# A change to a kernel

A Trainium2 kernel in raw Bass. Each change is traced through the code before it is run; then its result is given, and at the end why.

## The inputs

From the reference program:

~~~python
kernel_name = 'mk_sandwich_d1_jaxref_r8_69c598'
~~~

The reference program's inputs, by name, type and shape:

~~~text
L0_attn_x: float32 [1, 1024, 256]
L0_attn_W_dkv: float32 [256, 128]
L0_attn_W_dq: float32 [256, 128]
L0_attn_W_kr: float32 [256, 64]
L0_attn_W_qc: float32 [16, 128, 64]
L0_attn_W_qr: float32 [16, 128, 64]
L0_attn_W_uk: float32 [16, 128, 64]
L0_attn_W_uv: float32 [16, 128, 16]
L0_attn_W_o: float32 [256, 256]
L0_ffn_gate_W_packed: int32 [2048, 128]
L0_ffn_gate_scales: float32 [2048, 8]
L0_ffn_up_W_packed: int32 [2048, 128]
L0_ffn_up_scales: float32 [2048, 8]
L0_ffn_down_W_packed: int32 [256, 1024]
L0_ffn_down_scales: float32 [256, 64]
~~~

## The kernel

This version passes the check below. Parts that the changes do not touch are left out, as marked.

~~~python
import math
from contextlib import ExitStack
import numpy as np
import concourse.bass as bass
from concourse import mybir
F32 = mybir.dt.float32
F16 = mybir.dt.float16
BF16 = mybir.dt.bfloat16
I32 = mybir.dt.int32
ALU = mybir.AluOpType
ACT = mybir.ActivationFunctionType
AX = mybir.AxisListType
RMAX = bass.bass_isa.ReduceOp.max
T, E = 1024, 256
H, DKV, DC, DR, DH = 16, 128, 64, 64, 16
F = 2048
QB = 32
NB = T // 128
NT = F // 128
HG = 4
G = H // HG
U = NB * HG
EPS = 1e-5
GC = 0.7978845608028654
G3 = 0.044715
XS = 2.0 ** 11
WS = 2.0 ** 14
FS = 2.0 ** 11
CODE = 2.0 ** 14
IS = 2.0 ** -6
MASK = -1e38
def layer_kernel(nc, x, w_dkv, w_dq, w_kr, w_qc, w_qr, w_uk, w_uv, w_o, gate_w, gate_s, up_w, up_s,
                 down_w, down_s, rope_cos, rope_sin, out):
    with ExitStack() as ctx:
        def sb(name, shape, dt=F32):
            return ctx.enter_context(nc.sbuf_tensor(name, shape, dt))
        def sem(name):
            return ctx.enter_context(nc.semaphore(name))
        X = sb("X", [128, NB, E])
        XD = sb("XD", [128, 2, T], F16)
        CK = sb("CK", [128, 2, T], F16)
        WP = sb("WP", [128, 8192], F16)
        CA = sb("CA", [128, T])
        CB = sb("CB", [128, T])
        SS = sb("SS", [128, T])
        V = sb("V", [128, NB, H, DH + 1])
        QH = sb("QH", [128, 2, HG, T], F16)
        QL = sb("QL", [128, 2, HG, T], F16)
        KH = sb("KH", [128, 2, HG, T], F16)
        KL = sb("KL", [128, 2, HG, T], F16)
        PR = sb("PR", [128, 2, T])
        PT = sb("PT", [128, 2, HG, NB, 128])
        OT = sb("OT", [128, G, T])
        STG = sb("STG", [128, 2, 3, 512])
        WO = sb("WO", [128, 2, E])
        RAW = sb("RAW", [128, 2, 512], I32)
        BITS = sb("BITS", [128, 512], I32)
        DQ = sb("DQ", [128, 2, 1024])
        ident = sb("ident", [128, 128])
        identb = sb("identb", [128, 128], BF16)
        maskb = sb("maskb", [128, 128], BF16)
        ones = sb("ones", [128, 128])
        st6 = sb("st6", [128, NB, 6])
# ... lines 64 to 66 left out
        nrm = sb("nrm", [128, 32])
        mx = sb("mx", [128, 8])
        nb = sb("nb", [128, 8])
        SG = sb("SG", [128, 3, NT * 8])
        SM = sb("SM", [128, 8, NT])
        gx = sb("gx", [128, 16])
        rc = sb("rc", [128, 2, H])
        PS = ctx.enter_context(nc.psum_tensor("PS", [128, 8, 512], F32))
        pt = PT[:, :, :, :, :].rearrange("p a h b c -> p (a h b c)")
        xT = pt[:, 0:2048].rearrange("p (k t) -> p k t", k=2)
        CKV = pt[:, 2048:3072]
        r_qc = pt[:, 3072:4096].rearrange("p (h c) -> p h c", h=H)
        r_qr = pt[:, 4096:5120].rearrange("p (h c) -> p h c", h=H)
        r_uk = pt[:, 5120:6144].rearrange("p (h c) -> p h c", h=H)
        CF = pt[:, 6144:7168]
        w_dq_s = pt[:, 7168:7424].rearrange("p (k m) -> p k m", k=2)
        w_dkv_s = pt[:, 7424:7680].rearrange("p (k m) -> p k m", k=2)
        r_kr = pt[:, 7680:7808].rearrange("p (k m) -> p k m", k=2)
        ot = OT[:, :, :].rearrange("p g t -> p (g t)")
        WQ32 = ot[:, 0:2048].rearrange("p (h c) -> p h c", h=H)
        WUK32 = ot[:, 2048:3072].rearrange("p (q c) -> p q c", q=H // 2)
        w_uv_s = ot[:, 3072:3328].rearrange("p (h c) -> p h c", h=H)
        KR2 = ot[:, 3328:3584].rearrange("p (k m) -> p k m", k=2)
        KR2S = ot[:, 3584:3840].rearrange("p (k m) -> p k m", k=2)
        XN = PR[:, :, :].rearrange("p a (b c) -> p (a b) c", c=E)
        junk = STG[:, :, :, :].rearrange("p a b c -> p (a b c)")
        WQ = WP[:, 0:4096].rearrange("p (s h c) -> p s h c", s=2, h=H)
        WSW = WP[:, 4096:6144].rearrange("p (s q c) -> p s q c", s=2, q=H // 2)
        WUK = WP[:, 6144:8192].rearrange("p (s q c) -> p s q c", s=2, q=H // 2)
        WG = [q[:, 0, :, :].rearrange("p h t -> p (h t)").rearrange("p (k n) -> p k n", k=2)
              for q in (QH, QL)]
        WU = [q[:, 0, :, :].rearrange("p h t -> p (h t)").rearrange("p (k n) -> p k n", k=2)
              for q in (KH, KL)]
        WD = [WP[:, 4096 * s:4096 * (s + 1)].rearrange("p (n h) -> p n h", n=NT) for s in range(2)]
        X2 = pt[:, 0:2048].bitcast(F16).rearrange("p (s k t) -> p s k t", s=2, k=2)
        sq = pt[:, 2048:3072].rearrange("p (a t) -> p a t", a=2)
        inn = pt[:, 3072:4096].rearrange("p (a t) -> p a t", a=2)
        hg = pt[:, 4096:5120].rearrange("p (a t) -> p a t", a=2)
        itr = pt[:, 5120:6144].rearrange("p (a t) -> p a t", a=2)
        IH = pt[:, 6144:7680].bitcast(F16).rearrange("p (a s t) -> p a s t", a=3, s=2)
        AN = PR[:, 0, :].rearrange("p (a c) -> p a c", a=4)
        YB = PR[:, 1, :].rearrange("p (a c) -> p a c", a=4)
        AT = STG[:, 0, :, :].rearrange("p a c -> p (a c)")[:, 0:1024].rearrange(
            "p (a k t) -> p a k t", a=4, k=2)
        XN2 = STG[:, 1, :, :].rearrange("p a c -> p (a c)")[:, 0:1024].rearrange(
            "p (a c) -> p a c", a=4)
        NF, NR = nrm[:, 0:6], nrm[:, 8:14]
        DEN, rD, ESC, NESC, CEPS = (nrm[:, i:i + 1] for i in (16, 17, 18, 19, 20))
        f_dq, f_dkv, f_kr, f_q, f_uk, f_uv = (nrm[:, i:i + 1] for i in range(21, 27))
        tmp1, tmp2, tmp3 = (nrm[:, i:i + 1] for i in (27, 28, 29))
        GM, UM, GI, UI, K3, KT, KI = (SM[:, i, :] for i in range(7))
        ld_x, ld_w, ld_h, ld_rope, ld_wo, ld_s = (sem(s) for s in (
            "ld_x", "ld_w", "ld_h", "ld_rope", "ld_wo", "ld_s"))
        ld_raw = [sem("ld_raw0"), sem("ld_raw1")]
# ... lines 121 to 140 left out
        s_mx = sem("s_mx")
        s_ex = sem("s_ex")
        s_tp = sem("s_tp")
        s_te = sem("s_te")
        s_pv = sem("s_pv")
# ... lines 146 to 159 left out
        t_e = sem("t_e")
        t_st = sem("t_st")
        t_pw = sem("t_pw")
        t_y = sem("t_y")
        t_x = sem("t_x")
        t_xn = sem("t_xn")
        t_hi = sem("t_hi")
        t_lo = sem("t_lo")
        m_g, m_u, m_d = sem("m_g"), sem("m_u"), sem("m_d")
        m_sq, m_in, m_th, m_h, m_it, m_hi, m_lo = (sem(s) for s in (
            "m_sq", "m_in", "m_th", "m_h", "m_it", "m_hi", "m_lo"))
        s_out = sem("s_out")
        def bank(b, w=512):
            return PS[:, b, 0:w]
        def width(sb_):
            return (sb_ + 1) * 128
        def nbanks(i):
            return i // HG // 4 + 1
        def banks_before(n):
            g, i = divmod(n, U)
            return g * sum(nbanks(k) for k in range(U)) + sum(nbanks(k) for k in range(i))
        QJOBS = [(pr, hf, kind) for pr in range(HG // 2) for hf in range(2) for kind in "SABK"]
        CHUNKS = [(m, c) for m in range(2) for c in range(4)] + [(2, c) for c in range(4)]
        WJOBS = [(m, c, k) for m, c in CHUNKS for k in range(2)]
        job_at = [j * 3 // 2 for j in range(16)]
        wjob_at = [4 + j for j in range(24)]
        def aux_index(g, j):
            return 16 * g + j
        block = ctx.enter_context(nc.Block())
        @block.sync
        def _(sp):
            sp.dma_start(X[:, :, :], x.rearrange("o (b p) e -> p (o b) e", p=128)).then_inc(ld_x, 16)
            sp.dma_start(w_dq_s, w_dq.rearrange("(k p) m -> p k m", p=128)).then_inc(ld_w, 16)
            sp.dma_start(w_dkv_s, w_dkv.rearrange("(k p) m -> p k m", p=128)).then_inc(ld_w, 16)
# ... lines 194 to 211 left out
            for q, (m, c) in enumerate(CHUNKS):
                if q >= 2:
                    sp.wait_ge(s_bits, q - 1)
                if m < 2:
                    sp.dma_start(RAW[:, q % 2, :].rearrange("p (n w) -> p n w", n=4),
                                 (gw, uw)[m][:, 4 * c:4 * c + 4, :]).then_inc(ld_raw[q % 2], 16)
                else:
                    sp.dma_start(RAW[:, q % 2, :], dw[:, c // 2, 512 * (c % 2):512 * (c % 2 + 1)]
                                 ).then_inc(ld_raw[q % 2], 16)
# ... lines 221 to 226 left out
        def _(pool):
            nc.gpsimd.memset(ones[:, :], 1.0).then_inc(s_const, 1)
            nc.gpsimd.memset(powc[:, 0, :], -0.5).then_inc(s_const, 1)
            nc.gpsimd.memset(powc[:, 1, :], 0.5).then_inc(s_const, 1)
            nc.gpsimd.memset(ident[:, :], 0.0).then_inc(s_const, 1)
            nc.gpsimd.memset(identb[:, :], 0.0).then_inc(s_const, 1)
            nc.gpsimd.memset(maskb[:, :], 0.0).then_inc(s_const, 1)
            pool.wait_ge(s_const, 6)
            nc.gpsimd.affine_select(out=ident[:, :], in_=ident[:, :], compare_op=ALU.not_equal,
                                    fill=1.0, base=0, pattern=[[-1, 128]],
                                    channel_multiplier=1).then_inc(s_const, 1)
            nc.gpsimd.affine_select(out=identb[:, :], in_=identb[:, :], compare_op=ALU.not_equal,
                                    fill=1.0, base=0, pattern=[[-1, 128]],
                                    channel_multiplier=1).then_inc(s_const, 1)
            nc.gpsimd.affine_select(out=maskb[:, :], in_=maskb[:, :], compare_op=ALU.is_ge,
                                    fill=MASK, base=0, pattern=[[-1, 128]],
                                    channel_multiplier=1).then_inc(s_const, 1)
            pool.wait_ge(s_st, 1)
# ... lines 245 to 311 left out
            for s in range(NB + 3):
                if 0 <= s - 2 < NB:
# ... lines 314 to 321 left out
                    nc.gpsimd.tensor_tensor(rs[:, b:b + 1], rs[:, b:b + 1], powc[:, 0, 0:1],
                                            ALU.pow).then_inc(t_pw, 1)
            for k in range(2 * NT):
                pool.wait_ge(m_hi, k + 1)
                if k >= 3:
# ... lines 327 to 329 left out
            for b in range(NB):
# ... lines 331 to 333 left out
                pool.wait_ge(t_y, NB + b + 1)
                nc.gpsimd.tensor_tensor(X[:, b, :], X[:, b, :], YB[:, b % 4, :], ALU.add)\
                    .then_inc(t_x, 1)
        @block.scalar
        def _(act):
            act.wait_ge(ld_w, 112)
            for i, w in enumerate((w_dq_s, w_dkv_s, r_kr, r_qc, r_qr, r_uk)):
                n = w.shape[1] * w.shape[2]
                nc.scalar.activation(junk[:, 0:n].rearrange("p (a b) -> p a b", a=w.shape[1]), w,
                                     ACT.Square, accum_out=nrm[:, i:i + 1]).then_inc(s_sq, 1)
                act.wait_ge(s_sq, i + 1)
            for b in range(4):
                act.wait_ge(s_xtp, b + 1)
                hf, k = divmod(b, 2)
                nc.scalar.activation(xT[:, k, 512 * hf:512 * hf + 512], bank(b), ACT.Copy)\
                    .then_inc(s_xt, 1)
            act.wait_ge(s_wf, 2)
            nc.scalar.activation(WQ[:, 0, :, :], WQ32, ACT.Copy).then_inc(s_whi, 1)
            act.wait_ge(s_wf, 3)
            nc.scalar.activation(WUK[:, 0, :, :], WUK32, ACT.Copy).then_inc(s_whi, 1)
            for j in range(4):
                act.wait_ge(s_pj, j + 1)
                hf = j % 2
                dst = (XD, CK)[j // 2][:, 0, 512 * hf:512 * hf + 512]
                if j < 2:
                    nc.scalar.activation(dst, bank(4 + j), ACT.Copy).then_inc(s_phi, 1)
                else:
                    nc.scalar.activation(CKV[:, 512 * hf:512 * hf + 512], bank(4 + j), ACT.Copy)\
                        .then_inc(s_phi, 1)
                    nc.scalar.activation(dst, bank(4 + j), ACT.Copy).then_inc(s_phi, 1)
            def khi(g, j):
                pr, hf, _ = QJOBS[j]
                act.wait_ge(s_aux, aux_index(g, j) + 1)
                if g >= 2 and j == 3:
                    act.wait_ge(s_sc, U * (g - 1))
                for e, r in ((1, 0), (0, 64)):
                    nc.scalar.activation(KH[r:r + 64, g % 2, 2 * pr + e, 512 * hf:512 * hf + 512],
                                         PS[r:r + 64, 7, :], ACT.Copy, scale=1.0 / WS)\
                        .then_inc(s_ahi, 1)
            def whi(j):
                m, c, k = WJOBS[j]
                act.wait_ge(s_aux, 16 * G + j + 1)
                if j == 0:
                    act.wait_ge(s_sc, U * (G - 1))
                if m < 2:
                    nc.scalar.activation((WG, WU)[m][0][:, k, 512 * c:512 * c + 512], bank(7),
                                         ACT.Copy).then_inc(s_ahi, 1)
                else:
                    h, n0 = c // 2, 8 * (c % 2) + 4 * k
                    nc.scalar.activation(WD[0][:, n0:n0 + 4, 128 * h:128 * h + 128],
                                         bank(7).rearrange("p (n c) -> p n c", n=4), ACT.Copy)\
                        .then_inc(s_ahi, 1)
            def exps(n):
                i = n % U
                w = width(i // HG)
                act.wait_ge(s_nb, n + 1)
                if n >= 2:
                    act.wait_ge(s_tp, banks_before(n - 1))
                nc.scalar.activation(PR[:, n % 2, 0:w], PS[:, 2 * (n % 2):2 * (n % 2) + 2, :]
                                     .rearrange("p b c -> p (b c)")[:, 0:w], ACT.Exp,
                                     bias=nb[:, n % 8:n % 8 + 1], scale=ESC).then_inc(s_ex, 1)
            def evac(n):
                g, i = divmod(n, U)
                sb_, h = divmod(i, HG)
                u = g * NB + sb_
                if h == 0 and u >= 2:
                    act.wait_ge(s_pv, u - 1)
                for q in range(nbanks(i)):
                    act.wait_ge(s_tp, banks_before(n) + q + 1)
                    k = min(4, sb_ + 1 - 4 * q)
                    nc.scalar.activation(PT[:, u % 2, h, 4 * q:4 * q + k, :],
                                         bank(4 + (banks_before(n) + q) % 2, 128 * k)
                                         .rearrange("p (b c) -> p b c", c=128), ACT.Copy)\
                        .then_inc(s_te, 1)
            for j in (3, 7, 11, 15):
                khi(0, j)
            exps(0)
            exps(1)
            for g in range(G):
                for i in range(U):
                    n = g * U + i
                    evac(n)
                    if n + 2 < G * U:
                        exps(n + 2)
                    if g < G - 1 and i in job_at and QJOBS[job_at.index(i)][2] == "K":
                        khi(g + 1, job_at.index(i))
                    if g == G - 1 and i in wjob_at:
                        whi(wjob_at.index(i))
            for s in range(NB + 5):
                if 0 <= s - 1 < NB:
                    b = s - 1
                    act.wait_ge(t_b, b + 1)
                    nc.scalar.activation(AT[:, b % 4, :, :],
                                         bank(2 + b % 2, 256).rearrange("p (k t) -> p k t", k=2),
                                         ACT.Copy).then_inc(t_e, 1)
                if 0 <= s - 4 < NB:
                    b = s - 4
                    act.wait_ge(t_d, b + 1)
                    nc.scalar.activation(X2[:, 0, :, 128 * b:128 * b + 128],
                                         bank(6 + b % 2, 256).rearrange("p (k t) -> p k t", k=2),
                                         ACT.Copy).then_inc(t_hi, 1)
            for k in range(2 * NT):
                n = k % NT
                act.wait_ge(m_g, k + 1)
                if k >= 2:
                    act.wait_ge(m_in, k - 1)
                nc.scalar.activation(sq[:, k % 2, :], bank(k % 2), ACT.Square,
                                     scale=K3[:, n:n + 1]).then_inc(m_sq, 1)
                act.wait_ge(m_in, k + 1)
                nc.scalar.activation(inn[:, k % 2, :], inn[:, k % 2, :], ACT.Tanh,
                                     scale=KT[:, n:n + 1]).then_inc(m_th, 1)
                act.wait_ge(m_it, k + 1)
                if k >= 3:
                    act.wait_ge(m_d, k - 2)
                nc.scalar.activation(IH[:, k % 3, 0, :], itr[:, k % 2, :], ACT.Copy)\
                    .then_inc(m_hi, 1)
        @block.tensor
        def _(pe):
            def split_mm(out_, lhs, rhs, start=True, stop=True, check=True):
                nc.tensor.matmul(out_, lhs[0], rhs[0], start=start, stop=False,
                                 skip_group_check=not check)
                nc.tensor.matmul(out_, lhs[0], rhs[1], start=False, stop=False,
                                 skip_group_check=not check)
                return nc.tensor.matmul(out_, lhs[1], rhs[0], start=False, stop=stop,
                                        skip_group_check=not check)
            pe.wait_ge(s_const, 9)
            for hf in range(2):
                pe.wait_ge(s_xn, 4 * hf + 4)
                for k in range(2):
                    for b in range(4):
                        mm = nc.tensor.transpose(PS[:, 2 * hf + k, 128 * b:128 * b + 128],
                                                 XN[:, 4 * hf + b, 128 * k:128 * k + 128],
                                                 ident[:, :])
                    mm.then_inc(s_xtp, 1)
            pe.wait_ge(s_sq, 6)
# ... lines 469 to 480 left out
            for v in range(4):
                if v < 2:
                    pe.wait_ge(s_plo, v + 1)
                else:
                    pe.wait_ge(s_plo, 4)
                for a in range(2):
                    b = 2 * v + a
                    mm = nc.tensor.matmul(PS[:, 4 + v, 256 * a:256 * a + 256],
                                          CKV[:, 128 * b:128 * b + 128],
                                          w_uv_s.rearrange("p h c -> p (h c)"),
                                          start=True, stop=True)
                mm.then_inc(s_vp, 1)
            def qjob(g, j):
                pr, hf, kind = QJOBS[j]
                n = aux_index(g, j)
                if n >= 1:
                    pe.wait_ge(s_afr, n)
                q, cols = 2 * g + pr, slice(512 * hf, 512 * hf + 512)
                xd = (XD[:, 0, cols], XD[:, 1, cols])
                if kind == "S":
                    mm = split_mm(bank(7), (WSW[:, 0, q, :], WSW[:, 1, q, :]), xd)
                elif kind == "K":
                    mm = split_mm(bank(7), (WUK[:, 0, q, :], WUK[:, 1, q, :]),
                                  (CK[:, 0, cols], CK[:, 1, cols]))
                else:
                    h = 2 * q + (kind == "B")
                    mm = split_mm(bank(7), (WQ[:, 0, h, :], WQ[:, 1, h, :]), xd)
                mm.then_inc(s_aux, 1)
            def wjob(j):
                m, c, k = WJOBS[j]
                q = j // 2
                pe.wait_ge(s_afr, 16 * G + j)
                pe.wait_ge(s_deq, q + 1)
                for a in range(4):
                    if m < 2:
                        src = DQ[:, q % 2, 256 * a + 128 * k:256 * a + 128 * k + 128]
                    else:
                        src = DQ[:, q % 2, 128 * (4 * k + a):128 * (4 * k + a) + 128]
                    mm = nc.tensor.transpose(PS[:, 7, 128 * a:128 * a + 128], src, ident[:, :])
                mm.then_inc(s_aux, 1)
            def scores(n):
                g, i = divmod(n, U)
                sb_, h = divmod(i, HG)
                w = width(sb_)
                if n >= 2:
                    pe.wait_ge(s_ex, n - 1)
                if i == 0:
                    pe.wait_ge(s_qhi, 8 * (g + 1))
                    pe.wait_ge(s_qlo, 8 * (g + 1))
                    pe.wait_ge(s_afr, 16 * (g + 1))
                qs = [q[:, g % 2, h, 128 * sb_:128 * sb_ + 128] for q in (QH, QL)]
                for c in range((w + 511) // 512):
                    last = 512 * (c + 1) >= w
                    ks = [k[:, g % 2, h, 512 * c:min(w, 512 * c + 512)] for k in (KH, KL)]
                    o = PS[:, 2 * (n % 2) + c, 0:min(512, w - 512 * c)]
                    mm = split_mm(o, qs, ks, stop=not last)
                    if last:
                        mm = nc.tensor.matmul(o[:, o.shape[1] - 128:o.shape[1]], identb[:, :],
                                              maskb[:, :], start=False, stop=True)
                mm.then_inc(s_sc, 1)
            def transp(n):
                g, i = divmod(n, U)
                sb_ = i // HG
                pe.wait_ge(s_ex, n + 1)
                for q in range(nbanks(i)):
                    k = banks_before(n) + q
                    if k >= 2:
                        pe.wait_ge(s_te, k - 1)
                    for a in range(min(4, sb_ + 1 - 4 * q)):
                        b = 4 * q + a
                        mm = nc.tensor.transpose(PS[:, 4 + k % 2, 128 * a:128 * a + 128],
                                                 PR[:, n % 2, 128 * b:128 * b + 128], ident[:, :])
                    mm.then_inc(s_tp, 1)
            def pv(g, sb_):
                u = g * NB + sb_
                pe.wait_ge(s_te, banks_before(g * U + HG * sb_ + HG))
                pe.wait_ge(s_ov, u + 1)
                for b in range(sb_ + 1):
                    for h in range(HG):
                        mm = nc.tensor.matmul(PS[32 * h:32 * h + DH + 1, 6, 0:128],
                                              V[:, b, HG * g + h, :], PT[:, u % 2, h, b, :],
                                              start=(b == 0), stop=(b == sb_),
                                              tile_position=(0, 32 * h))
                mm.then_inc(s_pv, 1)
            pe.wait_ge(s_vs, 4)
            pe.wait_ge(s_plo, 6)
            pe.wait_ge(s_wlo, 2)
            pe.wait_ge(s_whi, 2)
            pe.wait_ge(s_wsw, 8)
            for j in range(16):
                qjob(0, j)
            scores(0)
            scores(1)
            for g in range(G):
                for i in range(U):
                    n = g * U + i
                    if g < G - 1 and i in job_at:
                        qjob(g + 1, job_at.index(i))
                    if g == G - 1 and i in wjob_at:
                        wjob(wjob_at.index(i))
                    transp(n)
                    if n + 2 < G * U:
                        scores(n + 2)
                    if i % HG == 0 and i > 0:
                        pv(g, i // HG - 1)
                pv(g, NB - 1)
            pe.wait_ge(ld_wo, 16)
            pe.wait_ge(s_ex, G * U)
            pe.wait_ge(s_te, banks_before(G * U))
            pe.wait_ge(s_afr, 16 * G + 24)
            pe.wait_ge(s_ov, G * NB + 1)
            for s in range(NB + 5):
                if s < NB:
                    b = s
                    if b >= 2:
                        pe.wait_ge(t_n, b - 1)
                    for g in range(G):
                        mm = nc.tensor.transpose(PS[:, b % 2, 128 * g:128 * g + 128],
                                                 OT[:, g, 128 * b:128 * b + 128], ident[:, :])
                    mm.then_inc(t_a, 1)
                if 0 <= s - 1 < NB:
# ... lines 602 to 605 left out
                    for k in range(2):
                        mm = nc.tensor.transpose(PS[:, 2 + b % 2, 128 * k:128 * k + 128],
                                                 AN[:, b % 4, 128 * k:128 * k + 128], ident[:, :])
                    mm.then_inc(t_b, 1)
                if 0 <= s - 2 < NB:
# ... lines 611 to 618 left out
                if 0 <= s - 4 < NB:
# ... lines 620 to 623 left out
                    for k in range(2):
                        mm = nc.tensor.transpose(PS[:, 6 + b % 2, 128 * k:128 * k + 128],
                                                 XN2[:, b % 4, 128 * k:128 * k + 128], ident[:, :])
                    mm.then_inc(t_d, 1)
            def down(k):
                c, n = divmod(k, NT)
                pe.wait_ge(m_hi, k + 1)
                pe.wait_ge(m_lo, k + 1)
                for a in range(4):
                    o = PS[:, 4 + 2 * c + a // 2, 256 * (a % 2):256 * (a % 2) + 256]
                    lh = [IH[:, k % 3, s, 128 * a:128 * a + 128] for s in range(2)]
                    mm = split_mm(o, lh, [WD[s][:, n, :] for s in range(2)],
                                  start=(n == 0 and a % 2 == 0), stop=(n == NT - 1), check=False)
                mm.then_inc(m_d, 1)
            pe.wait_ge(t_lo, NB)
            pe.wait_ge(t_y, NB)
            for k in range(2 * NT + 2):
                if k < 2 * NT:
                    c, n = divmod(k, NT)
                    xs = [[X2[:, s, kc, 512 * c:512 * c + 512] for s in range(2)]
                          for kc in range(2)]
                    for w, b0, done in ((WG, 0, m_g), (WU, 2, m_u)):
                        if k >= 2:
                            pe.wait_ge(m_h if b0 == 0 else m_it, k - 1)
                        for kc in range(2):
                            mm = split_mm(bank(b0 + k % 2),
# ... lines 650 to 655 left out
        def _(dve):
            chain = [0]
            def link(ins):
                chain[0] += 1
                ins.then_inc(s_v, 1)
                dve.wait_ge(s_v, chain[0])
            V_ = nc.vector
# ... lines 663 to 727 left out
            for j in range(4):
                hf = j % 2
                cols = slice(512 * hf, 512 * hf + 512)
                dve.wait_ge(s_phi, j + 1 if j < 2 else 2 + 2 * (j - 1))
                t = (XD, CK)[j // 2]
                V_.tensor_tensor(t[:, 1, cols], bank(4 + j), t[:, 0, cols], ALU.subtract)\
                    .then_inc(s_plo, 1)
            dve.wait_ge(ld_rope, 64)
            for hf in range(2):
# ... lines 737 to 746 left out
                for e in range(2):
                    r = slice(64 * e, 64 * e + 64)
                    for k, src in ((KH, hi), (KL, lo)):
                        for bf in range(2):
                            for pr in range(2):
                                i = V_.tensor_copy(k[r, bf, 2 * pr + e, cols], src[r, :])
                i.then_inc(s_plo, 1)
                dve.wait_ge(s_plo, 5 + hf)
# ... lines 755 to 761 left out
            def qwork(g, j):
                pr, hf, kind = QJOBS[j]
                n, m = aux_index(g, j), 4 * g + j // 4
                cols = slice(512 * hf, 512 * hf + 512)
                dve.wait_ge(s_aux, n + 1)
                if kind == "K":
                    dve.wait_ge(s_ahi, 2 * (m + 1))
                    for e, r in ((1, 0), (0, 64)):
                        i = V_.scalar_tensor_tensor(
                            out=KL[r:r + 64, g % 2, 2 * pr + e, cols], in0=PS[r:r + 64, 7, :],
                            scalar=1.0 / WS, in1=KH[r:r + 64, g % 2, 2 * pr + e, cols],
                            op0=ALU.mult, op1=ALU.subtract)
                    i.then_inc(s_afr, 1)
                    return
                k = "SAB".index(kind)
                if k == 0 and m >= 2:
                    dve.wait_ge(s_qlo, 2 * (m - 1))
                tab = (SS, CA, CB)[k]
                V_.tensor_tensor(STG[:, m % 2, k, :], bank(7), tab[:, cols], ALU.mult)\
                    .then_inc(s_afr, 1)
            def qhi(g, m):
                n = 4 * g + m
                pr, hf = m // 2, m % 2
                if g >= 2 and m == 0:
                    dve.wait_ge(s_sc, U * (g - 1))
                dve.wait_ge(s_rot, 2 * (n + 1))
                for e in range(2):
                    V_.tensor_copy(QH[:, g % 2, 2 * pr + e, 512 * hf:512 * hf + 512],
                                   STG[:, n % 2, 1 + e, :]).then_inc(s_qhi, 1)
            def maxima(n):
                i = n % U
                w = width(i // HG)
                dve.wait_ge(s_sc, n + 1)
                if n >= 8:
                    dve.wait_ge(s_ex, n - 7)
                V_.tensor_reduce(mx[:, n % 4:n % 4 + 1], PS[:, 2 * (n % 2):2 * (n % 2) + 2, :]
                                 .rearrange("p b c -> p (b c)")[:, 0:w], AX.X, ALU.max)\
                    .then_inc(s_mx, 1)
                dve.wait_ge(s_mx, n + 1)
                V_.tensor_scalar(nb[:, n % 8:n % 8 + 1], mx[:, n % 4:n % 4 + 1], NESC, None,
                                 ALU.mult).then_inc(s_nb, 1)
            def take_out(u):
                g, sb_ = divmod(u, NB)
                dve.wait_ge(s_pv, u + 1)
                V_.tensor_copy(OT[:, g, 128 * sb_:128 * sb_ + 128], PS[:, 6, 0:128])\
                    .then_inc(s_ov, 1)
            def scale_factors():
                dve.wait_ge(ld_s, 48)
                for m, dst in ((0, GM), (1, UM), (2, gx[:, 2:3])):
                    src = SG[:, m, :]
                    if m < 2:
                        src = src.rearrange("p (n b) -> p n b", b=8)
                    low = SM[:, 7, 0:dst.shape[1]]
                    link(V_.tensor_reduce(dst, src, AX.X, ALU.max))
                    link(V_.tensor_reduce(low, src, AX.X, ALU.min))
                    link(V_.scalar_tensor_tensor(out=dst, in0=low, scalar=-1.0, in1=dst,
                                                 op0=ALU.mult, op1=ALU.max))
                link(V_.tensor_scalar(SM[:, 0:2, :], SM[:, 0:2, :], 1e-6, None, ALU.max))
                link(V_.tensor_reduce(gx[:, 0:2], SM[:, 0:2, :], AX.X, ALU.max))
                V_.tensor_scalar(gx[:, 2:3], gx[:, 2:3], 1e-6, None, ALU.max).then_inc(s_sm, 1)
                link(V_.reciprocal(SM[:, 2:4, :], SM[:, 0:2, :]))
                dve.wait_ge(s_gm, 1)
                link(V_.reciprocal(gx[:, 8:11], gx[:, 4:7]))
                for m in range(2):
                    sv = SG[:, m, :].rearrange("p (n b) -> p n b", b=8)
                    link(V_.scalar_tensor_tensor(
                        out=sv, in0=sv, scalar=FS * CODE,
                        in1=SM[:, 2 + m, :].unsqueeze(2).broadcast_to([128, NT, 8]),
                        op0=ALU.mult, op1=ALU.mult))
                link(V_.tensor_scalar(SG[:, 2, :], SG[:, 2, :], gx[:, 10:11], FS * CODE, ALU.mult,
                                      ALU.mult))
                link(V_.tensor_scalar(K3, GM, math.sqrt(G3) / (XS * FS), None, ALU.mult))
                link(V_.tensor_scalar(KT, GM, GC / (XS * FS), None, ALU.mult))
                link(V_.tensor_tensor(KI, GM, UM, ALU.mult))
                link(V_.tensor_scalar(tmp1, gx[:, 8:9], gx[:, 9:10], None, ALU.mult))
                link(V_.tensor_scalar(KI, KI, tmp1, 0.5 * IS / (XS * FS) ** 2, ALU.mult, ALU.mult))
                link(V_.tensor_scalar(tmp2, tmp1, gx[:, 10:11], IS * FS, ALU.mult, ALU.mult))
                V_.tensor_scalar(CEPS, tmp2, tmp2, EPS, ALU.mult, ALU.mult).then_inc(s_sf, 1)
            def spread(q):
                raw = RAW[:, q % 2, :]
                y, t = (STG[:, 0, k, :].bitcast(I32) for k in range(2))
                if q == 0:
                    dve.wait_ge(s_qlo, 8 * G)
                dve.wait_ge(ld_raw[q % 2], 16 * (q // 2 + 1))
                link(V_.scalar_tensor_tensor(out=y, in0=raw, scalar=12, in1=raw,
                                             op0=ALU.logical_shift_left, op1=ALU.bitwise_or))
                link(V_.tensor_scalar(t, y, 0x00070007, 9, ALU.bitwise_and,
                                      ALU.logical_shift_left))
                link(V_.tensor_scalar(y, y, 0x00080008, 12, ALU.bitwise_and,
                                      ALU.logical_shift_left))
                if q >= 1:
                    dve.wait_ge(s_deq, q)
                V_.tensor_tensor(BITS[:, :], t, y, ALU.bitwise_or).then_inc(s_bits, 1)
            def wlo(j):
                m, c, k = WJOBS[j]
                dve.wait_ge(s_ahi, 8 * G + j + 1)
                if m < 2:
                    cols = slice(512 * c, 512 * c + 512)
                    w = (WG, WU)[m]
                    V_.tensor_tensor(w[1][:, k, cols], bank(7), w[0][:, k, cols], ALU.subtract)\
                        .then_inc(s_afr, 1)
                else:
                    h, n0 = c // 2, 8 * (c % 2) + 4 * k
                    V_.tensor_tensor(WD[1][:, n0:n0 + 4, 128 * h:128 * h + 128],
                                     bank(7).rearrange("p (n c) -> p n c", n=4),
                                     WD[0][:, n0:n0 + 4, 128 * h:128 * h + 128],
                                     ALU.subtract).then_inc(s_afr, 1)
            for m in range(4):
                for j in range(4 * m, 4 * m + 4):
                    qwork(0, j)
                qhi(0, m)
            maxima(0)
            maxima(1)
            scale_factors()
            for g in range(G):
                if g == G - 1:
                    spread(0)
                for i in range(U):
                    n = g * U + i
                    if n + 2 < G * U:
                        maxima(n + 2)
                    if g < G - 1:
                        if i in job_at:
                            j = job_at.index(i)
                            qwork(g + 1, j)
                            if j % 4 == 1 and j > 4:
                                qhi(g + 1, j // 4 - 1)
                        if i == 26:
                            qhi(g + 1, 3)
                    elif i in wjob_at:
                        j = wjob_at.index(i)
                        wlo(j)
                    if g == G - 1 and i % 2 == 1 and i // 2 + 1 < 12:
                        spread(i // 2 + 1)
                    if i % HG == 0 and i > 0:
                        take_out(g * NB + i // HG - 1)
                take_out(g * NB + NB - 1)
            def norm_stats(src, b, eps, done):
                link(V_.bn_stats(st6[:, b, :], src))
                link(V_.bn_aggr(mv[:, b, :], st6[:, b, :]))
                V_.tensor_scalar(rs[:, b:b + 1], mv[:, b, 1:2], eps, None, ALU.add)\
                    .then_inc(done, 1)
            for s in range(NB + 5):
                if s < NB:
                    b = s
# ... lines 907 to 909 left out
                    if b >= 4:
                        dve.wait_ge(t_b, b - 3)
                    V_.tensor_tensor(AN[:, b % 4, :].rearrange("p (h c) -> p h c", c=DH),
                                     t[:, :, 0:DH],
                                     rc[:, b % 2, :].unsqueeze(2).broadcast_to([128, H, DH]),
                                     ALU.mult).then_inc(t_n, 1)
                if 0 <= s - 2 < NB:
# ... lines 917 to 919 left out
                    dve.wait_ge(t_pw, 2 * b + 1)
                    V_.tensor_scalar(YB[:, b % 4, :], bank(4 + b % 2, 256), mv[:, b, 0:1],
                                     rs[:, b:b + 1], ALU.subtract, ALU.mult).then_inc(t_y, 1)
                    dve.wait_ge(t_x, b + 1)
# ... lines 924 to 931 left out
                if 0 <= s - 4 < NB:
# ... lines 933 to 935 left out
                    V_.tensor_tensor(X2[:, 1, :, cols],
                                     bank(6 + b % 2, 256).rearrange("p (k t) -> p k t", k=2),
                                     X2[:, 0, :, cols], ALU.subtract).then_inc(t_lo, 1)
            for k in range(2 * NT):
                n = k % NT
                dve.wait_ge(m_sq, k + 1)
                V_.scalar_tensor_tensor(out=inn[:, k % 2, :], in0=sq[:, k % 2, :], scalar=1.0,
# ... lines 943 to 955 left out
            for b in range(NB):
                o = PS[:, 4 + b // 2, 256 * (b % 2):256 * (b % 2) + 256]
                dve.wait_ge(m_d, NT * (b // 4 + 1))
                norm_stats(o, b, CEPS, t_st)
                dve.wait_ge(t_pw, 2 * NB + b + 1)
# ... lines 961 to 964 left out
_INS = ["L0_attn_x", "L0_attn_W_dkv", "L0_attn_W_dq", "L0_attn_W_kr", "L0_attn_W_qc", "L0_attn_W_qr",
        "L0_attn_W_uk", "L0_attn_W_uv", "L0_attn_W_o", "L0_ffn_gate_W_packed", "L0_ffn_gate_scales",
        "L0_ffn_up_W_packed", "L0_ffn_up_scales", "L0_ffn_down_W_packed", "L0_ffn_down_scales"]
def _rope_constants():
    half = DR // 2
    freqs = np.exp(np.arange(half, dtype=np.float32) * np.float32(-math.log(10000.0) / half))
    ang = (np.arange(T, dtype=np.float32)[None, :] * freqs[:, None].astype(np.float32))
    cos = (np.cos(ang.astype(np.float64)) / WS).astype(np.float32)
    sin = (np.sin(ang.astype(np.float64)) / WS).astype(np.float32)
    return np.concatenate([cos] * 4), np.concatenate([-sin, sin] * 2)
def kernel(**inputs):
# ... lines 976 to 982 left out
    for name, a in [(n, inputs[n]) for n in _INS] + [("rope_cos", cos), ("rope_sin", sin)]:
        a = _np.ascontiguousarray(a)
        arrays[f"in_{name}_dram"] = a
        args.append(nc.dram_tensor(f"in_{name}_dram", a.shape, _mybir.dt.from_np(a.dtype),
                                   kind="ExternalInput").ap())
    out = nc.dram_tensor("out_0_dram", (1, T, E), F32, kind="ExternalOutput").ap()
# ... lines 989 to 992 left out
~~~

## The check

Each version is built for the chip and then run in the instruction-level simulator with its race detector on. The run must end, and the outputs must be finite and agree with the reference within bounds. A version can fail by a data race, a semaphore race, a deadlock, NaN or inf, wrong values, a read of memory that it has not written, or a refusal by the build. The simulator fills memory that was never written with NaN and refuses most reads of bytes that still belong to an earlier tile.

## Change 1, to the kernel above

~~~diff
--- before.py
+++ after.py
@@ -48,7 +48,7 @@
         QL = sb("QL", [128, 2, HG, T], F16)
         KH = sb("KH", [128, 2, HG, T], F16)
         KL = sb("KL", [128, 2, HG, T], F16)
-        PR = sb("PR", [128, 2, T])
+        PR = sb("PR", [128, 4, 512])
         PT = sb("PT", [128, 2, HG, NB, 128])
         OT = sb("OT", [128, G, T])
         STG = sb("STG", [128, 2, 3, 512])
@@ -89,6 +89,7 @@
         KR2 = ot[:, 3328:3584].rearrange("p (k m) -> p k m", k=2)
         KR2S = ot[:, 3584:3840].rearrange("p (k m) -> p k m", k=2)
         XN = PR[:, :, :].rearrange("p a (b c) -> p (a b) c", c=E)
+        pr = PR[:, :, :].rearrange("p a c -> p (a c)")
         junk = STG[:, :, :, :].rearrange("p a b c -> p (a b c)")
         WQ = WP[:, 0:4096].rearrange("p (s h c) -> p s h c", s=2, h=H)
         WSW = WP[:, 4096:6144].rearrange("p (s q c) -> p s q c", s=2, q=H // 2)
@@ -104,8 +105,8 @@
         hg = pt[:, 4096:5120].rearrange("p (a t) -> p a t", a=2)
         itr = pt[:, 5120:6144].rearrange("p (a t) -> p a t", a=2)
         IH = pt[:, 6144:7680].bitcast(F16).rearrange("p (a s t) -> p a s t", a=3, s=2)
-        AN = PR[:, 0, :].rearrange("p (a c) -> p a c", a=4)
-        YB = PR[:, 1, :].rearrange("p (a c) -> p a c", a=4)
+        AN = pr[:, 0:1024].rearrange("p (a c) -> p a c", a=4)
+        YB = pr[:, 1024:2048].rearrange("p (a c) -> p a c", a=4)
         AT = STG[:, 0, :, :].rearrange("p a c -> p (a c)")[:, 0:1024].rearrange(
             "p (a k t) -> p a k t", a=4, k=2)
         XN2 = STG[:, 1, :, :].rearrange("p a c -> p (a c)")[:, 0:1024].rearrange(
@@ -169,6 +170,7 @@
         m_sq, m_in, m_th, m_h, m_it, m_hi, m_lo = (sem(s) for s in (
             "m_sq", "m_in", "m_th", "m_h", "m_it", "m_hi", "m_lo"))
         s_out = sem("s_out")
+        ps = PS[:, :, :].rearrange("p b c -> p (b c)")
         def bank(b, w=512):
             return PS[:, b, 0:w]
         def width(sb_):
@@ -178,6 +180,21 @@
         def banks_before(n):
             g, i = divmod(n, U)
             return g * sum(nbanks(k) for k in range(U)) + sum(nbanks(k) for k in range(i))
+        SMALL = U // 2
+        def after(i):
+            if i < HG:
+                return -2 + i // 2
+            if i < SMALL:
+                return i - HG
+            return {SMALL: SMALL - 3, SMALL + 1: SMALL - 1}.get(i, i - 2)
+        def slot(base, n):
+            i = n % U
+            w, a = width(i // HG), (i % HG if i < SMALL else 2 * (i % 2))
+            return base[:, 512 * a:512 * a + w]
+        LEAD = {i: [m for m in range(U + HG) if (after(m % U) + (m // U) * U) == i]
+                for i in range(-2, U)}
+        SOON = {i: [m for m in range(U + HG)
+                    if max(after(m % U) + (m // U) * U, m - 2) == i] for i in range(-2, U)}
         QJOBS = [(pr, hf, kind) for pr in range(HG // 2) for hf in range(2) for kind in "SABK"]
         CHUNKS = [(m, c) for m in range(2) for c in range(4)] + [(2, c) for c in range(4)]
         WJOBS = [(m, c, k) for m, c in CHUNKS for k in range(2)]
@@ -387,10 +404,10 @@
                 i = n % U
                 w = width(i // HG)
                 act.wait_ge(s_nb, n + 1)
-                if n >= 2:
-                    act.wait_ge(s_tp, banks_before(n - 1))
-                nc.scalar.activation(PR[:, n % 2, 0:w], PS[:, 2 * (n % 2):2 * (n % 2) + 2, :]
-                                     .rearrange("p b c -> p (b c)")[:, 0:w], ACT.Exp,
+                last = n - i + after(i)
+                if last >= 0:
+                    act.wait_ge(s_tp, banks_before(last + 1))
+                nc.scalar.activation(slot(pr, n), slot(ps, n), ACT.Exp,
                                      bias=nb[:, n % 8:n % 8 + 1], scale=ESC).then_inc(s_ex, 1)
             def evac(n):
                 g, i = divmod(n, U)
@@ -407,14 +424,15 @@
                         .then_inc(s_te, 1)
             for j in (3, 7, 11, 15):
                 khi(0, j)
-            exps(0)
-            exps(1)
+            for m in SOON[-2] + SOON[-1]:
+                exps(m)
             for g in range(G):
                 for i in range(U):
                     n = g * U + i
                     evac(n)
-                    if n + 2 < G * U:
-                        exps(n + 2)
+                    for m in SOON[i]:
+                        if g * U + m < G * U:
+                            exps(g * U + m)
                     if g < G - 1 and i in job_at and QJOBS[job_at.index(i)][2] == "K":
                         khi(g + 1, job_at.index(i))
                     if g == G - 1 and i in wjob_at:
@@ -432,16 +450,21 @@
                     nc.scalar.activation(X2[:, 0, :, 128 * b:128 * b + 128],
                                          bank(6 + b % 2, 256).rearrange("p (k t) -> p k t", k=2),
                                          ACT.Copy).then_inc(t_hi, 1)
-            for k in range(2 * NT):
+            def square(k):
                 n = k % NT
                 act.wait_ge(m_g, k + 1)
                 if k >= 2:
                     act.wait_ge(m_in, k - 1)
                 nc.scalar.activation(sq[:, k % 2, :], bank(k % 2), ACT.Square,
                                      scale=K3[:, n:n + 1]).then_inc(m_sq, 1)
+            square(0)
+            for k in range(2 * NT):
+                n = k % NT
                 act.wait_ge(m_in, k + 1)
                 nc.scalar.activation(inn[:, k % 2, :], inn[:, k % 2, :], ACT.Tanh,
                                      scale=KT[:, n:n + 1]).then_inc(m_th, 1)
+                if k + 1 < 2 * NT:
+                    square(k + 1)
                 act.wait_ge(m_it, k + 1)
                 if k >= 3:
                     act.wait_ge(m_d, k - 2)
@@ -522,8 +545,9 @@
                 g, i = divmod(n, U)
                 sb_, h = divmod(i, HG)
                 w = width(sb_)
-                if n >= 2:
-                    pe.wait_ge(s_ex, n - 1)
+                last = n - i + after(i)
+                if last >= 0:
+                    pe.wait_ge(s_ex, last + 1)
                 if i == 0:
                     pe.wait_ge(s_qhi, 8 * (g + 1))
                     pe.wait_ge(s_qlo, 8 * (g + 1))
@@ -532,7 +556,7 @@
                 for c in range((w + 511) // 512):
                     last = 512 * (c + 1) >= w
                     ks = [k[:, g % 2, h, 512 * c:min(w, 512 * c + 512)] for k in (KH, KL)]
-                    o = PS[:, 2 * (n % 2) + c, 0:min(512, w - 512 * c)]
+                    o = slot(ps, n)[:, 512 * c:min(w, 512 * c + 512)]
                     mm = split_mm(o, qs, ks, stop=not last)
                     if last:
                         mm = nc.tensor.matmul(o[:, o.shape[1] - 128:o.shape[1]], identb[:, :],
@@ -549,7 +573,8 @@
                     for a in range(min(4, sb_ + 1 - 4 * q)):
                         b = 4 * q + a
                         mm = nc.tensor.transpose(PS[:, 4 + k % 2, 128 * a:128 * a + 128],
-                                                 PR[:, n % 2, 128 * b:128 * b + 128], ident[:, :])
+                                                 slot(pr, n)[:, 128 * b:128 * b + 128],
+                                                 ident[:, :])
                     mm.then_inc(s_tp, 1)
             def pv(g, sb_):
                 u = g * NB + sb_
@@ -569,8 +594,8 @@
             pe.wait_ge(s_wsw, 8)
             for j in range(16):
                 qjob(0, j)
-            scores(0)
-            scores(1)
+            for m in LEAD[-2] + LEAD[-1]:
+                scores(m)
             for g in range(G):
                 for i in range(U):
                     n = g * U + i
@@ -579,8 +604,9 @@
                     if g == G - 1 and i in wjob_at:
                         wjob(wjob_at.index(i))
                     transp(n)
-                    if n + 2 < G * U:
-                        scores(n + 2)
+                    for m in LEAD[i]:
+                        if g * U + m < G * U:
+                            scores(g * U + m)
                     if i % HG == 0 and i > 0:
                         pv(g, i // HG - 1)
                 pv(g, NB - 1)
@@ -794,8 +820,7 @@
                 dve.wait_ge(s_sc, n + 1)
                 if n >= 8:
                     dve.wait_ge(s_ex, n - 7)
-                V_.tensor_reduce(mx[:, n % 4:n % 4 + 1], PS[:, 2 * (n % 2):2 * (n % 2) + 2, :]
-                                 .rearrange("p b c -> p (b c)")[:, 0:w], AX.X, ALU.max)\
+                V_.tensor_reduce(mx[:, n % 4:n % 4 + 1], slot(ps, n), AX.X, ALU.max)\
                     .then_inc(s_mx, 1)
                 dve.wait_ge(s_mx, n + 1)
                 V_.tensor_scalar(nb[:, n % 8:n % 8 + 1], mx[:, n % 4:n % 4 + 1], NESC, None,
@@ -870,16 +895,14 @@
                 for j in range(4 * m, 4 * m + 4):
                     qwork(0, j)
                 qhi(0, m)
-            maxima(0)
-            maxima(1)
+            for m in SOON[-2] + SOON[-1]:
+                maxima(m)
             scale_factors()
             for g in range(G):
                 if g == G - 1:
                     spread(0)
                 for i in range(U):
                     n = g * U + i
-                    if n + 2 < G * U:
-                        maxima(n + 2)
                     if g < G - 1:
                         if i in job_at:
                             j = job_at.index(i)
@@ -891,6 +914,9 @@
                     elif i in wjob_at:
                         j = wjob_at.index(i)
                         wlo(j)
+                    for m in SOON[i]:
+                        if g * U + m < G * U:
+                            maxima(g * U + m)
                     if g == G - 1 and i % 2 == 1 and i // 2 + 1 < 12:
                         spread(i // 2 + 1)
                     if i % HG == 0 and i > 0:
~~~

### Trace

1. Hunks in order.
 - `PR` becomes [128,4,512]: same 8192 bytes per partition.
 - `pr` is its flat 2048-column view. `AN` and `YB` are re-cut from it.
 - `ps`, `SMALL`, `after`, `slot`, `LEAD`, `SOON` are new: score slots in PSUM banks 0-3 and in `PR`.
 - ACT `exps`: new `s_tp` wait, new slots.
 - ACT loop: `exps` issued from `SOON[i]`, still ahead of `khi` and `whi`.
 - ACT feed-forward loop: `square(k+1)` moves ahead of the `m_it` wait (`m_g`, `m_in`, `m_sq`).
 - PE `scores`: new `s_ex` wait and slot. `transp` reads `slot(pr, n)`. Issue follows `LEAD`.
 - DVE `maxima`: reads `slot(ps, n)`. Prologue from `SOON`.
 - DVE loop: `maxima` moves from the head of the iteration to after `qwork`/`qhi`/`wlo`.

2. Views. `XN` from [128,4,512] with c=256 gives (4·2) blocks of 256, the same flat order as before. `AN = pr[:, 0:1024]` and `YB = pr[:, 1024:2048]` are the same bytes as the old `PR[:, 0]` and `PR[:, 1]`. Does another `pr` shadow the view? The `QJOBS` comprehension has its own scope. `khi`, `qjob` and `qwork` bind it locally. The DVE body has `for pr in range(2)`, but the DVE code uses only `slot(ps, n)`. `exps` and `transp` see the outer view in the printed lines.

3. Schedule tables by hand, U=32, SMALL=16. `after`: 0,1 → -2; 2,3 → -1; 4..15 → i-4; 16 → 13; 17 → 15; 18..31 → i-2.
 `LEAD`: [-2]=0,1; [-1]=2,3; [0]=4; [11]=15; [12] empty; [13]=16; [14] empty; [15]=17; [16]=18; [29]=31; [30]=32,33; [31]=34,35. Every score is issued once, in rising order.
 `SOON` uses `max(after, m - 2)`: [-2]=0; [-1]=1; [0]=2; [1]=3; [4]=6 (after(6)=2, m-2=4); [14]=16; [30]=32; [31]=33. Entries 34 and 35 would fall at 32 and 33, which are not keys, but the next group's `SOON[0]` and `SOON[1]` issue its m=2 and 3. So no unit is lost, and maxima and exps of n always sit in iteration n-2.

4. Does `scores` overwrite a live PSUM slot? n=4 uses bank 0, last used by n=0, and waits `s_ex` ≥ 1. n=16 uses banks 0 and 1, last used by 12 and 13, and waits 14. n=17 uses banks 2 and 3 (14, 15) and waits 16. n=18 waits 17 for unit 16. n=32 and 33 use banks 0 and 1 of unit 30, and wait 31. n=34 and 35 wait 32 for unit 31. Each exp follows its maximum through `s_nb`, so both readers are finished.
 Widths: i<16 has w ≤ 512, one bank. Later units reach 1024+1024=2048 columns, inside banks 0-3. Each `o` is one bank's piece, so a starting matmul clears has_written only in its own unit's bank.

5. Does `exps` overwrite a live `PR` slot? The wait `banks_before(last + 1)` counts all transposed banks through `last`, which is the slot's previous user by the same table: n=4 waits 1, n=16 waits `banks_before(14)`=14. Ordered.

6. The first use of banks 0-3 in scores(0..3) follows `pe.wait_ge(s_plo, 6)` and the earlier `s_vs` waits. The rotation code between is left out; the wait on `s_plo` 6 stands behind its last printed DVE copy. No fault appears from the printed part.

7. The moved `maxima` needs its neighbours on DVE examined. The new iteration is:
 `qwork(g + 1, j)` ... then `for m in SOON[i]: ... maxima(g * U + m)`.
 ACT's iteration is `evac(n)`, then `exps(g * U + m)`, then `khi(g + 1, job_at.index(i))`.
 Question: can `qwork` need something that ACT issues only after an exp whose maximum DVE has not yet computed?
 For kind K, `qwork` has `dve.wait_ge(s_ahi, 2 * (m + 1))`, and the increments come from `khi`, two each.

8. First trips, g=0. `job_at` = 0,1,3,4,6,7,... so jobs 0,1,2 at i=0,1,3 are S, A, B. They wait only on `s_aux`, from PE, which issues them before `transp(i)`. At i=0 DVE does qwork(1,0) and then maxima(2). At i=1, maxima(3). At i=2, maxima(4). At i=3, qwork(1,2) and then maxima(5). `s_nb` is now 6.

9. Trip i=4: job 3, `QJOBS[3]` = (0,0,"K").
 DVE: qwork(1,3) has n=19, m=4·1+0=4. It waits `s_aux` ≥ 20, then `s_ahi` ≥ 10. The prologue's four `khi(0, ...)` calls gave `s_ahi`=8, so DVE needs khi(1,3).
 ACT, iteration 4: evac(4), then `SOON[4]`=[6], so exps(6) with `act.wait_ge(s_nb, 7)`. Only after it does the program reach khi(1,3).
 `s_nb` is 6, and its seventh increment is in maxima(6), which DVE issues in i=4 after qwork(1,3).
 So DVE waits for `s_ahi`, ACT waits for `s_nb`, and each increment lies behind the other's wait in its own queue.

10. Can another increment break this? In the printed lines `s_nb` is raised only in `maxima`, and `s_ahi` only in `khi` and `whi`. `whi` runs only for g = G-1 = 3. The Trainium skill gives ScalarE and VectorE strict FIFO queues, so khi(1,3) cannot pass exps(6), nor maxima(6) pass qwork(1,3).
 Does ACT reach exps(6) at all? evac(4) needs transp(4). That needs `s_ex` ≥ 5 from exps(4), whose maximum was in i=2, so it proceeds. PE can run qjob(1,3), since its wait `s_afr` ≥ 19 is met by qwork(1,2) at i=3. PE then stops soon after, at transp(6), for lack of `s_ex` 7. Pool cannot supply either semaphore in the printed lines.
 The removed lines `if n + 2 < G * U: maxima(n + 2)` stood ahead of `qwork`, so `s_nb` reached 7 before DVE blocked. That order is gone.

11. The last group has the same shape. `wlo(j)` waits `s_ahi` ≥ 8·G + j + 1 from `whi(j)`, issued after ACT's exps(i+2), while maxima(i+2) now follows `wlo`. The run would not get that far.

12. The feed-forward `square(k+1)`: for k=0 it waits `m_g` ≥ 2, given by PE's second gate, and for k=2 it waits `m_in` ≥ 2, already met by the loop's wait of 3. It writes `sq[:, (k+1) % 2]`, whose earlier reader is covered by `m_in`. Some DVE lines there are left out; the point lies after the stall.

13. Weighing. The slot geometry and its waits hold. The circular wait at g=0, i=4 is certain on every schedule, because it is fixed by program order on two in-order engines. It comes long before any output and before the feed-forward edit. No race was found ahead of it. The forecast is a deadlock between VectorE's wait on `s_ahi` ≥ 10 and ScalarE's wait on `s_nb` ≥ 7.

Verdict before the run: it deadlocks (chance of passing: 2 in 100).

### Result

The version deadlocked.

~~~text
DeadlockException: Deadlock detected!
simulate(): machine quiescent with 20 timeline(s) still parked — deadlock:
  core 0 I-185: parked on SemWait { wait: SyncWait { sync_type: semaphore, id: 138, ant_name: Some("s_qhi"), wait_mode: sem_ge_imm, wait_value: Some(10), wait_reg: None }, receive_overhead_ns: 35 }
  core 0 I-1910: parked on SemWait { wait: SyncWait { sync_type: semaphore, id: 135, ant_name: Some("s_afr"), wait_mode: sem_ge_imm, wait_value: Some(20), wait_reg: None }, receive_overhead_ns: 29 }
  core 0 I-559: parked on SemWait { wait: SyncWait { sync_type: semaphore, id: 127, ant_name: Some("s_nb"), wait_mode: sem_ge_imm, wait_value: Some(7), wait_reg: None }, receive_overhead_ns: 4 }
  core 0 I-5860: parked on SemWait { wait: SyncWait { sync_type: semaphore, id: 136, ant_name: Some("s_ahi"), wait_mode: sem_ge_imm, wait_value: Some(10), wait_reg: None }, receive_overhead_ns: 7 }
[cut]
~~~

## Trying a fix

Steps 9 and 11 found it. `s_ahi` 10 is VectorE's wait in `qwork(1, 3)`, `s_nb` 7 ScalarE's in `exps(6)`. `s_afr` 20 is PE's in `qjob(1, 4)`, before step 10's `transp(6)`. ScalarE must issue `khi` and `whi` before `exps`, keeping the new `maxima` place.

~~~diff
--- before.py
+++ after.py
@@ -431,11 +431,11 @@
                     n = g * U + i
                     evac(n)
-                    for m in SOON[i]:
-                        if g * U + m < G * U:
-                            exps(g * U + m)
                     if g < G - 1 and i in job_at and QJOBS[job_at.index(i)][2] == "K":
                         khi(g + 1, job_at.index(i))
                     if g == G - 1 and i in wjob_at:
                         whi(wjob_at.index(i))
+                    for m in SOON[i]:
+                        if g * U + m < G * U:
+                            exps(g * U + m)
             for s in range(NB + 5):
                 if 0 <= s - 1 < NB:
~~~

`khi` and `whi` need only `s_aux` and old `s_sc` counts. PE issues that job ahead of `transp(n)`, which `evac(n)` already awaits, so `s_ahi` rises without `maxima(n + 2)`. VectorE then reaches `maxima`, and `exps` follows. No count or buffer changes. The remaining risk is a fault hidden until now: the early use of banks 1 and 3, the Pool lines left out, or `square(k + 1)`. None shows in the printed waits. Chance of passing: 87 in 100.

The patched version passed the check.

The run confirms that the cycle at group 0, i=4 is cured; the patched version was not run on a chip. It passed as a whole, so the early use of banks 1 and 3 and the move of `square(k + 1)` were not tested alone. The patch gives up issuing `exps` ahead of `khi` and `whi`. Putting the `maxima` loop back ahead of `qwork` would also break the cycle, but takes back that move.

## Why change 1 failed

The rule comes from the code: an increment that stands behind a wait in program order cannot help to satisfy that wait. The starting kernel also put `exps` ahead of `khi`, but its `maxima(n + 2)` stood before `qwork` and protected these lines. The Trainium skill's page on debugging hangs lists unsatisfiable semaphore waits as a usual cause, so a chip would likely hang too (not run).

The trace in hindsight. The forecast was right, by the true cause. Steps 7 and 9 and the `s_nb` count of step 8 decided it.

Step 8 is false in "They wait only on `s_aux`": `qwork(1, 0)` has k=0 and m=4, so it also waits `s_qlo` ≥ 6. That wait was evidently met, since the run reached job 3.

Step 10 is false in "PE then stops soon after, at transp(6)": at i=6 `qjob(1, 4)` comes first and stops PE.

Step 11's second cycle is real in the printed order; the patched version lacks it, because `whi` moved too. Steps 6 and 12 leaned partly on left-out lines; the patched version supports their closure, in the simulator.

To carry over. When work is moved later in one engine's program, check each wait it now stands behind: follow that wait's increment on the engine that raises it, and see whether anything ahead of the increment there waits, directly or through further engines, for the moved work.
